# A change to a kernel

A Trainium2 kernel in raw Bass. Each change is traced through the code before it is run; then its result is given, and at the end why.

## The inputs

From the reference program:

~~~python
kernel_name = 'mk_conv_seq_d2_conv_nchw256_8c8d96'
~~~

The reference program's inputs, by name, type and shape:

~~~text
x: float32 [4, 256, 64, 64]
L0_conv_w1: float32 [128, 256, 7, 7]
L0_conv_b1: float32 [128]
L0_conv_w2: float32 [49, 128, 1, 1]
L0_conv_b2: float32 [49]
L1_conv_w1: float32 [64, 256, 1, 1]
L1_conv_g1: float32 [64]
L1_conv_b1: float32 [64]
L1_conv_w2: float32 [64, 64, 3, 3]
L1_conv_g2: float32 [64]
L1_conv_b2: float32 [64]
L1_conv_w3: float32 [256, 64, 1, 1]
L1_conv_g3: float32 [256]
L1_conv_b3: float32 [256]
~~~

## The kernel

This version passes the check below. Parts that the changes do not touch are left out, as marked.

~~~python
from contextlib import ExitStack
import numpy as np
import concourse.bass as bass
from concourse import mybir
F32 = mybir.dt.float32
F32R = mybir.dt.float32r
ALU = mybir.AluOpType
ACT = mybir.ActivationFunctionType
AX_X = mybir.AxisListType.X
P = 128
B, C, H, W = 4, 256, 64, 64
CB = C // P
K = 7
KK = K * K
KP = KK - 1
# ... lines 16 to 20 left out
PAD = K // 2
# ... lines 22 to 28 left out
NF = K * KP
BANK = 10 * KP
# ... lines 31 to 35 left out
DIRECT = {0: 10, 3: 12, 4: 11}
PART, WHOLE = 0, 1
SUMS = {3: [(PART, 0, 4.0, 2, 0), (PART, 1, 4.0, 3, 1), (WHOLE, 0, 2.0, 1, 0),
# ... lines 39 to 43 left out
WHOLES = [t[1] for v in (3, 6) for t in SUMS[v] if t[0] == WHOLE]
MADE = {3: len(SUMS[3]), 6: len(SUMS[3]) + len(SUMS[6])}
WHOLE_AT = [n + 1 for n, t in enumerate(SUMS[3] + SUMS[6]) if t[0] == WHOLE]
ORDER = [(TWO, 0), (ONE, 0), (MINUS, 0), (TWO, 1), (ONE, 1), (MINUS, 1), (HALF1, 0), (MHALF, 0), (HALF1, 1), (MHALF, 1),
# ... lines 48 to 51 left out
CHUNKS = len(ORDER)
NCHUNK = PAIRS * CHUNKS
# ... lines 54 to 57 left out
SLOTS = CHUNKS // 2
# ... lines 59 to 70 left out
def chunk_of(k):
    s, c = divmod(k, CHUNKS)
    return s, order_of(s)[c][0], order_of(s)[c][1]
def chunk_at(s, point, cb):
    return CHUNKS * s + order_of(s).index((point, cb))
def order_of(s):
    return ORDER if s else FIRST
def bank_of(s, point):
    if s == 0:
        return FIRST_BANKS[point]
    return 3 if (s, point) == (1, HALF1) else BANKS[point]
BY_POOL = (ONE, MINUS)
def signals(k):
    mine = chunk_of(k)[1] in BY_POOL
    return sum((chunk_of(i)[1] in BY_POOL) == mine for i in range(k + 1))
(C_ONE, C_SUM, C_DIFF, C_TWO), C_HALF, C_MHALF, C_ZERO, C_INF, COMBOS = range(4), 7, 11, 15, 16, 17
def build(nc, x, w1, b1, w2, b2, v1, g1, c1, v2, g2, c2, v3, g3, c3, out):
    bands = nc.dram_tensor("bands", (2 * BANDS,), F32, kind="Internal").ap()
    x1_dram = nc.dram_tensor("x1_dram", (STEPS, CB, P, SPX), F32, kind="Internal").ap()
    y1_dram = nc.dram_tensor("y1_dram", (STEPS, MID1, SPX), F32, kind="Internal").ap()
    top = ExitStack()
    with top:
        def sem(name):
            return top.enter_context(nc.semaphore(name))
        def sb(stack, name, shape, dt=F32):
# ... lines 96 to 103 stand in the diff
        stats1 = sb(top, "stats1", [MID1, 2 * STEPS, 6])
        bn = sb(top, "bn", [P, 8])
        l0 = ExitStack()
        w_hi = sb(l0, "w_hi", [P, CB, NW, NF], F32R)
        w_lo = sb(l0, "w_lo", [P, CB, NW, NF], F32R)
        ring = sb(l0, "ring", [P, RING, 2, SIG], F32R)
        xbuf = sb(l0, "xbuf", [P, XBUFS, XLEN])
        l0e = ExitStack()
        gap = sb(l0e, "gap", [P, C])
        raw2 = sb(l0e, "raw2", [P, 4, PXB])
        l0e.close()
        pairs2 = sb(l0, "pairs2", [P, 4 * 8 * JN * 4])
        whole = sb(l0, "whole", [P, TBUFS, SIG])
        l0r = ExitStack()
        v1pack = sb(l0r, "v1pack", [P, CB, P], F32R)
        bias = sb(l0r, "bias", [P, BANK])
        wide = sb(l0r, "wide", [P, 4, 4, K * SW])
        up = sb(l0r, "up", [P, 4, 3 * KP])
        dn = sb(l0r, "dn", [P, 4, 3 * KP])
        edge = sb(l0r, "edge", [P, 8])
        inside = sb(l0r, "inside", [P, 4, K])
        smx = sb(l0r, "smx", [P, 3, 16])
        w2T = sb(l0r, "w2T", [P, KP])
        l0a = ExitStack()
        w1raw = sb(l0a, "w1raw", [P, CB, P, KK])
        wf = sb(l0a, "wf", [P, K, NF])
# ... lines 130 to 136 left out
        b2row = sb(l0a, "b2row", [1, KP])
# ... lines 138 to 162 left out
        sums = sb(l1, "sums", [P, 8])
# ... lines 164 to 206 left out
        prep_pe, prep_dve = sem("prep_pe"), sem("prep_dve")
        weff_done, whi_done, wf_done, wlo_done = sem("weff_done"), sem("whi_done"), sem("wf_done"), sem("wlo_done")
        v1_hi_done, v1_lo_done = sem("v1_hi_done"), sem("v1_lo_done")
        wmade, wsum_hi_done, wsum_lo_done = sem("wmade"), sem("wsum_hi_done"), sem("wsum_lo_done")
        stage_zero, product_done, staged = sem("stage_zero"), sem("product_done"), sem("staged")
# ... lines 212 to 270 left out
        def last_unit(t):
            return max(i for i, (h, tt) in enumerate(UNITS) if tt == t)
# ... lines 273 to 310 left out
        def hT_bank(k):
            return ps[:, (0, 1, 4, 5)[k % 4], :]
        def f_banks(m):
            at = (0, 4, 6, 2)[m % 4]
            return ps[:, at:at + 2, :]
# ... lines 316 to 323 left out
        def psX(g, h):
            return [ps[:, 0, :], ps[:, 1, :]] if second(g, h) else [ps[:, 3, :], ps[:, 4, :]]
# ... lines 326 to 357 left out
        turn_of = {t[0:3]: n for n, t in enumerate(turns)}
# ... lines 359 to 366 left out
        def turn_bank(kind, g, i):
            return ps[:, turn_bank_at(kind, g, i), :]
# ... lines 369 to 376 left out
                    eng.wait_ge(xT_lo_done, x_count(gb, ib))
                else:
                    eng.wait_ge(y1_done, 2 * gb + ib + 1)
            else:
                if g >= DRAIN - 1:
                    eng.wait_ge(comb_done, COMBOS * PAIRS)
            return turn_bank(kind, g, i)
        PIECES = [(0, 0, HR + 1), (1, 0, HR + 1), (0, HR + 1, SH), (1, HR + 1, SH)] + [(i, 0, SH) for i in range(2, 8)]
        def h1_part(h1, i, a, r0, r1):
            return h1[64 * a:64 * a + 64, i // 2, i % 2, a + r0:a + r1, 1:SW + 1]
        def y_part(i, a, r0, r1):
            return y[64 * a:64 * a + 64, i, r0 * SW:r1 * SW].rearrange("p (r c) -> p r c", c=SW)
        C2_ORDER = [0, 2, 1, 3] + list(range(4, 16))
        def store_out(sp, u):
            n, cb = u // 2, u % 2
            for h in range(2):
                sp.wait_ge(f_out, 4 * u + 2 * h + 2)
                sp.dma_start(out[n, cb * P:(cb + 1) * P, 32 * h:32 * h + 32, :],
                             out_place(u)[:, 32 * h:32 * h + 32, :]).then_inc(out_stored, 16)
        def v2_of(rows, ty):
            at = (ty % 2) * 3 * MID1
            return psR[ty // 2][rows, at:at + 3 * MID1].rearrange("p (t m) -> p t m", m=MID1)
        def v2_blocks(v):
            even, odd = slice(0, MID1), slice(MID1, P)
# ... lines 401 to 406 stand in the diff
            return t.rearrange("p (t m) -> p t m", m=KP)
        def column_ps(i):
            return psW[i % 4][:, 0:64 * K].rearrange("p (t m) -> p t m", m=64)[:, :, 0:KP]
        def load_w1(eng, i):
            kb, lo, hi = W1_PARTS[i]
            eng.dma_start(w1raw[:, kb, lo:hi, :].rearrange("p c t -> p (c t)"),
                          w1[:, kb * P + lo:kb * P + hi, :, :].rearrange("o c u v -> o (c u v)")
                          ).then_inc(w1_loaded[i], 16)
        @block.sync
        def _(sp):
            def load_x(i):
                if i >= 2 * PAIRS:
                    return
                n, a, cb = i // 4, (i // 2) % 2, i % 2
                if i >= XBUFS:
                    k = chunk_at((i - XBUFS) // 2, INF, (i - XBUFS) % 2)
                    sp.wait_ge(sig_dve, signals(k))
                src = x[n, cb * P:(cb + 1) * P].rearrange("p (r a) w -> p r a w", a=2)[:, :, a, :]
                sp.dma_start(xflat(i)[:, 0:SH * XC].rearrange("p (r c) -> p r c", c=XC)[:, :, 2 * PAD:2 * PAD + W], src
                             ).then_inc(x_loaded[i % XBUFS], 16)
            sp.dma_start(w2raw[:, :], w2.rearrange("k o a b -> k (o a b)")).then_inc(w2_loaded, 16)
            sp.dma_start(v1raw[:, :], v1.rearrange("m c a b -> m (c a b)")).then_inc(small_loaded, 16)
            sp.dma_start(b1s[:, :], b1.rearrange("(p a) -> p a", a=1)).then_inc(small_loaded, 16)
            sp.dma_start(b2raw[:, :], b2.rearrange("(a k) -> a k", a=1)).then_inc(small_loaded, 16)
# ... lines 431 to 437 left out
            size = P * 16 * K * SW
# ... lines 439 to 441 left out
            for g in range(2):
                for i, t in enumerate((g1, c1, g2, c2)):
                    sp.dma_start(bn[64 * g:64 * g + 64, i:i + 1], t.rearrange("(p a) -> p a", a=1)).then_inc(bn_loaded, 16)
            for i, t in enumerate((g3, c3)):
# ... lines 446 to 467 left out
            def spill(s, first):
# ... lines 469 to 472 left out
                sp.dma_start(up[0:P - 2, cols, :], logit[2:P, cols, 0:3 * KP]).then_inc(spilled, 16)
                sp.dma_start(dn[2:P, cols, :], logit[0:P - 2, cols, BANK - 3 * KP:BANK]).then_inc(spilled, 16)
            def scatter(s, b):
# ... lines 476 to 479 left out
                n = (K - 1) * SW + K
# ... lines 481 to 591 left out
        def _(pool):
# ... lines 593 to 607 left out
            for i, off in enumerate((0, 64, -64)):
# ... lines 609 to 622 left out
            def sig_lo(k):
                pool.wait_ge(sig_hi_done, k + 1)
                pool.tensor_tensor(split(k, 1), positions(whole[:, k % TBUFS, :], 0, 2), split(k, 0).bitcast(F32), ALU.subtract
                                   ).then_inc(sig_lo_done, 1)
            def c_of(i):
                pool.wait_ge(b_done, i + 1)
                n = SH * XC // 2
                for j in range(2):
                    if j:
                        pool.wait_ge(c_done, 2 * i + j)
                    a, b = (xflat(i)[:, o + n * j:o + n * (j + 1)] for o in (0, 4))
                    pool.tensor_tensor(a, b, a, ALU.subtract).then_inc(c_done, 1)
            def pads(i):
                s, cb = divmod(i, 2)
                if i + XBUFS >= 2 * PAIRS:
                    return
                pool.wait_ge(sig_dve, signals(chunk_at(s, INF, cb)))
                pool.memset(xflat(i)[:, 0:2 * PAD], 0.0).then_inc(pads_done, 1)
                pool.memset(xflat(i)[:, XC - 2:XC - 2 + (SH - 1) * XC].rearrange("p (r c) -> p r c", c=XC)[:, :, 0:8], 0.0).then_inc(pads_done, 1)
                pool.memset(xflat(i)[:, SH * XC - 2:XLEN], 0.0).then_inc(pads_done, 1)
            def slot(k):
                if 0 < k < NCHUNK - RING + 2:
                    sig_lo(k + RING - 2)
                if 0 < k < NCHUNK - RING + 1:
                    signal(k + RING - 1)
                for i in range(2 * PAIRS):
                    if i >= EARLY and k == chunk_at(i // 2, TWO, i % 2) - RING + 4:
# ... lines 650 to 657 stand in the diff
            sig_lo(3)
            signal(4)
            for k in range(NCHUNK):
                slot(k)
            pool.wait_ge(chunk_done, NCHUNK)
            pool.wait_ge(sig_lo_done, NCHUNK)
            for t in (v2_hi, v2_lo, v3_hi, v3_lo):
                pool.memset(t[:, :, :].bitcast(F32), 0.0).then_inc(corners, 1)
            pool.wait_ge(corners, 4)
            pool.wait_ge(unit_done, len(UNITS) * STEPS)
            pool.wait_ge(y_done, 2 * STEPS)
            done = 0
            for t in (h1_hi, h1_lo):
                if t is h1_lo:
                    pool.wait_ge(x1_stored[1], 16 * STEPS)
                    pool.wait_ge(y1_stored[1], 16 * STEPS // 2)
                    pool.wait_ge(y1_stat, 2 * STEPS)
                for a, e in ((1, 0), (0, SH)):
                    if done:
                        pool.wait_ge(borders, done)
                    pool.memset(t[64 * a:64 * a + 64, :, :, e, 1:SW + 1].bitcast(F32), 0.0).then_inc(borders, 1)
                    done += 1
                pool.wait_ge(borders, done)
                for e in (0, SW + 1):
# ... lines 682 to 685 left out
            for i in range(8):
                pool.wait_ge(centered, 2 * i + 2)
                pool.tensor_tensor(h2_lo[:, i, :], y[:, i, :], h2_hi[:, i, :].bitcast(F32), ALU.subtract
                                   ).then_inc(h2_lo_done, 1)
        @block.scalar
        def _(act):
            def copy(dst, src):
                return act.activation(dst, src, ACT.Copy)
            for i in range(2):
                load_w1(act, i)
            act.wait_ge(prep_pe, 3)
            for kb in range(CB):
                copy(v1pack[:, kb, 0:MID1], psXT[:, kb * MID1:(kb + 1) * MID1]).then_inc(v1_hi_done, 1)
            act.wait_ge(consts, 11)
            def sig_hi(k):
                made(act, k)
                if k >= RING:
                    act.wait_ge(chunk_done, k - RING + 1)
                copy(split(k, 0), positions(whole[:, k % TBUFS, :], 0, 2)).then_inc(sig_hi_done, 1)
            def whole_hi(i):
                cb, j = divmod(i, len(WHOLES))
                act.wait_ge(wmade, MADE[6] * cb + WHOLE_AT[j])
                copy(w_hi[:, cb, WHOLES[j], :], wsum[:, i % 3, :]).then_inc(wsum_hi_done, 1)
            def stage_copy(i):
# ... lines 710 to 720 stand in the diff
                if cb:
                    act.wait_ge(wmade, MADE[3] if v <= 3 else MADE[6])
# ... lines 723 to 746 stand in the diff
                    act.wait_ge(y_done, before_half(g, h))
                for cb in range(CB):
                    copy(x1_of(g, h)[1][:, cb, :], psX(g, h)[cb]).then_inc(x1_hi_done, 1)
            def x_out(g, h):
                if g >= DRAIN:
                    act.wait_ge(x1_stored[h], 16 * g)
                elif h == 1 and g < DRAIN - 1:
                    act.wait_ge(x1_stored[0], 16 * (g + 1))
                elif h == 0 and g:
                    act.wait_ge(x1_stored[1], 16 * g)
                for cb in range(CB):
                    if late(g, h):
                        act.wait_ge(x1_lo_done, 4 * g + 2 * h + cb + 1)
                    copy(x1_of(g, h)[0][:, cb, :], psX(g, h)[cb]).then_inc(x1_done, 1)
                act.wait_ge(x1_done, 4 * g + 2 * h + 2)
                act.dma_start(x1_dram[g][:, :, h * HALF:(h + 1) * HALF].rearrange("b p e -> p b e"),
                              x1_of(g, h)[0][:, :, :]).then_inc(x1_stored[h], 16)
            def xT(g, pt):
                act.wait_ge(xt_done, x_count(g, pt))
                wait_xT(act, g, pt)
                copy(xT_pair(g, pt)[0], turn_bank("x", g, pt).rearrange("p (t c) -> p t c", c=C)).then_inc(xT_hi_done, 1)
            def bandhi(g, t):
                act.wait_ge(bt_done, NT * g + t + 1)
                wait_slot(act, g, t)
                lo, hi = band_cols(t)
                copy(by_fours(band_at(g, t)[0][:, band_rows(t), :]), window_of(turn_bank("band", g, t)[:, lo:hi])).then_inc(band_hi_done, 1)
            def yhalf(g, h):
# ... lines 774 to 778 left out
                copy(y1_of(g)[:, h, :], turn_bank("proj", g, h)[MID1:P, :]).then_inc(yhalf_done, 1)
# ... lines 780 to 821 left out
            def half(q):
                conv, first, image, tail, coming, soft = schedule(q)
                for part in range(2 * SLOTS + 1):
# ... lines 825 to 834 left out
                    if part % 2 and conv is not None and 1 < first + part // 2 < NCHUNK - RING + 2:
                        sig_hi(first + part // 2 + RING - 2)
# ... lines 837 to 852 left out
            def prepare(parts):
                act.wait_ge(corners, 4)
                act.wait_ge(vt_done, 2)
                for a in parts:
                    rows = slice(64 * a, 64 * a + 64)
                    for dst, ty in v2_blocks(v2_hi)[3 * a:3 * a + 3]:
                        copy(dst, v2_of(rows, ty)).then_inc(v_hi_done, 1)
                    copy(v3_hi[rows, a, :], psR[1][rows, C:2 * C]).then_inc(v_hi_done, 1)
                    copy(vT[rows, :], psR[1][rows, C:2 * C]).then_inc(vT_done, 1)
# ... lines 862 to 877 left out
            for n, (i, r0, r1) in enumerate(PIECES):
# ... lines 879 to 884 left out
                for a in range(2):
                    copy(h1_part(h1_hi, i, a, r0, r1), y_part(i, a, r0, r1)).then_inc(h1_hi_done, 1)
            act.wait_ge(h1_lo_done, 2 * len(PIECES))
            for n, k in enumerate(C2_ORDER):
                act.wait_ge(c2_done, n + 1)
                copy(y[:, k // 2, (k % 2) * HALF:(k % 2 + 1) * HALF], ps[:, k % 8, :]).then_inc(c2_copied, 1)
            def hT_hi(k):
# ... lines 892 to 894 left out
                copy(hT[:, k % 2, :, 0:P], hT_bank(k).rearrange("p (t c) -> p t c", c=P)).then_inc(hT_hi_done, 1)
            root(2, BN2_ROOT)
            act.wait_ge(bn_dve, BN2_END)
            for i in range(8):
                if i == 0:
                    act.wait_ge(c2_copied, 16)
                act.activation(y[:, i, :], y[:, i, :], ACT.Relu, bias=shift[:, 1:2], scale=scale[:, 1:2],
                               accum_out=sums[:, i:i + 1]).then_inc(relu2, 1)
                if i:
                    for k in (2 * i - 2, 2 * i - 1):
                        hT_hi(k)
            for k in (14, 15):
                hT_hi(k)
            root(3, BN3_ROOT)
            act.wait_ge(bn_dve, BN3_END)
            for u in range(8):
                cb = u % 2
                if u == 0:
                    act.wait_ge(hT_ps, 16)
                    act.wait_ge(h2_lo_done, 8)
                else:
                    act.wait_ge(f_out, 4 * u)
                for k in range(4):
                    h, a = divmod(k, 2)
                    act.wait_ge(f_added, 4 * u + k + 1)
                    act.activation(out_place(u)[:, 32 * h + a:32 * h + 32:2, :].rearrange("p r (c b) -> p b r c", b=2),
                                   x1_place(u)[:, 2 * a:2 * a + 2, h * HALF:(h + 1) * HALF].rearrange("p b (r c) -> p b r c", c=SW),
                                   ACT.Relu, bias=shift[:, 2 + cb:3 + cb]).then_inc(f_out, 1)
        @block.tensor
        def _(pe):
            def mm3(dst, l_hi, l_lo, r_hi_, r_lo_, first, last, **kw):
                pe.matmul(dst, l_hi, r_hi_, start=first, stop=False, **kw)
                pe.matmul(dst, l_hi, r_lo_, start=False, stop=False, **kw)
# ... lines 928 to 937 stand in the diff
            def turned(i):
                pe.wait_ge(staged, i + 1)
                if i >= 4:
                    pe.wait_ge(wf_done, i - 3)
                    if (i - 4) % K in DIRECT:
                        pe.wait_ge(wlo_done, len(DIRECT) * ((i - 4) // K) + sorted(DIRECT).index((i - 4) % K) + 1)
                for t in range(4):
                    n = 64 + KP if t else KP
                    mm = pe.transpose(psW[i % 4][:, P * (3 - t):P * (3 - t) + n], stage(i)[0:n, P * t:P * t + P], ident[0:n, 0:n])
                mm.then_inc(weff_done, 1)
            pe.wait_ge(masked, 1)
            pe.wait_ge(w2_loaded, 16)
# ... lines 950 to 957 stand in the diff
                pe.transpose(psXT[:, kb * MID1:(kb + 1) * MID1], v1raw[:, kb * P:(kb + 1) * P],
                             ident[0:MID1, 0:MID1]).then_inc(prep_pe, 1)
            pe.wait_ge(prep_dve, 3)
# ... lines 961 to 984 stand in the diff
                            pe.wait_ge(wf_done, CB * K)
                            pe.wait_ge(wlo_done, CB * len(DIRECT))
                        if point == ZERO:
                            pe.wait_ge(v1_lo_done, CB)
                    elif cb == 0 and s == 1:
                        before = {TWO: comb(0, C_HALF - 1), ONE: comb(0, C_ONE), MINUS: comb(0, C_DIFF), HALF1: comb(0, C_MHALF - 1),
                                  MHALF: comb(1, C_DIFF), ZERO: comb(1, C_HALF - 1), INF: comb(1, C_ONE)}
                        pe.wait_ge(comb_done, before[point])
                    elif cb == 0:
                        if point in (TWO, ONE, MINUS):
                            pe.wait_ge(comb_done, comb(s - 1, {TWO: C_ZERO, ONE: C_INF, MINUS: C_ZERO - 1}[point]))
                        else:
                            pe.wait_ge(comb_done, comb(s, {HALF1: C_ONE, MHALF: C_DIFF, ZERO: C_HALF - 1, INF: C_MHALF - 1}[point]))
                todo = [(q, rho) for q in range(len(taps)) for rho in range(4)]
                cut = len(todo) // 2
                for q, rho in todo[:cut] if part == 0 else todo[cut:]:
                    at = 16 * (JN * rho + q)
                    hi, lo = (ring[:, k % RING, i, at:at + P] for i in range(2))
                    w = taps[q]
                    mm = mm3(ps[:, bank_of(s, point), KP * rho:KP * rho + NF], hi, lo, w_hi[:, cb, w, :], w_lo[:, cb, w, :],
                             (cb, q, rho) == (0, 0, 0), (cb, q, rho) == (CB - 1, len(taps) - 1, 3), skip_group_check=True)
                if part == 1:
                    mm.then_inc(chunk_done, 1)
# ... lines 1008 to 1057 left out
            def proj(g, h):
                bank = take_bank(pe, "proj", g, h)
                for cb in range(CB):
                    pe.wait_ge(x1_hi_done, 4 * g + 2 * h + cb + 1)
                    pe.wait_ge(x1_lo_done, 4 * g + 2 * h + cb + 1)
                    for j, r in enumerate(x1_of(g, h)[1:3]):
# ... lines 1064 to 1111 left out
                    unit(g, 7)
                    x_T(g + 1, 0)
                    unit(g, 8)
                    proj(g, 0)
                    band_T(g + 1, 0)
                    unit(g, 9)
                    band_T(g + 1, 1)
                    x_T(g + 1, 1)
                else:
                    x_T(g + 1, 0)
                    unit(g, 7)
                    proj(g, 0)
                    band_T(g + 1, 0)
                    unit(g, 8)
                    band_T(g + 1, 1)
                    unit(g, 9)
                    x_T(g + 1, 1)
            def half(q):
                conv, first, image, tail, coming, soft = schedule(q)
                for part in range(2 * SLOTS + 1):
                    if part == 5 and tail is not None:
                        proj(tail, 1)
                    if image is not None:
                        for i in image_parts(q, part):
# ... lines 1136 to 1141 stand in the diff
                unit(g, 1)
                band_T(g, 3)
                proj(g - 1, 1)
                if g > DRAIN:
                    x_T(g, 2)
                unit(g, 2)
                band_T(g, 4)
                unit(g, 3)
                band_T(g, 5)
                if g > DRAIN:
                    x_T(g, 3)
                unit(g, 4)
                band_T(g, 6)
                unit(g, 5)
                band_T(g, 7)
                unit(g, 6)
                between(g)
            def prepare():
                pe.wait_ge(v_loaded, 16 * 4)
                pe.wait_ge(x1_lo_done, 4 * STEPS - 2)
                pe.wait_ge(x1_done, 4 * STEPS - 2)
                for k in range(2):
                    for t in range(6 - 3 * k):
                        mm = pe.transpose(psR[k][:, t * MID1:(t + 1) * MID1], v2raw[0:MID1, :, 6 * k + t::9],
# ... lines 1166 to 1176 left out
            def average(k, col):
                pe.wait_ge(bn_dve, k)
                pe.matmul(ps[:, 7, 0:1], gavg[:, :], mv[:, col:col + 1], start=True, stop=True).then_inc(bn_pe, 1)
            pe.wait_ge(bn_dve, BN1_STAT)
            pe.matmul(ps[:, 7, 0:2], gavg[0:MID1, :], mv[0:MID1, 0:2], start=True, stop=True).then_inc(bn_pe, 1)
            pe.wait_ge(band_lo_done, NT * STEPS)
            spare = [b for b in (turn_bank_at("band", STEPS - 1, t) for t in (NT - 1, NT - 2)) if b != 7][0]
            for i in range(14):
                pe.matmul(ps[:, spare, 0:P], ident[:, :], ident[:, :], start=True, stop=True)
# ... lines 1186 to 1189 left out
            for k in C2_ORDER:
                n1, b, h = k // 4, (k // 2) % 2, k % 2
                if k >= 8:
                    pe.wait_ge(c2_copied, C2_ORDER.index(k - 8) + 1)
                taps = sorted(range(6), key=lambda t: (b + t % 3 - 1) % 2)
                for i, t in enumerate(taps):
# ... lines 1196 to 1202 left out
                    mm = mm3(ps[:, k % 8, :], v2_hi[:, t, :], v2_lo[:, t, :],
# ... lines 1204 to 1206 left out
            def warm(count):
                for i in range(count):
                    pe.matmul(ps[:, 3, :], v2_hi[:, 0, :], v2_hi[:, 0:4, :].rearrange("p t m -> p (t m)"), start=True, stop=True)
# ... lines 1210 to 1214 left out
            def hT_of(k):
                i, h = divmod(k, 2)
# ... lines 1217 to 1223 left out
            def gram(k):
                pe.wait_ge(hT_hi_done, k + 1)
                pe.wait_ge(hT_lo_done, k + 1)
                for t in range(4):
                    mm = pe.matmul(ps[:, 2, 0:2 * P], hT[:, k % 2, t, 0:P], hT[:, k % 2, t, :], start=(k, t) == (0, 0), stop=(k, t) == (15, 3))
# ... lines 1229 to 1238 left out
                if m == 3:
                    pe.wait_ge(bn_dve, BN3_READ)
                elif m >= 4:
                    pe.wait_ge(f_added, m - 3)
                for b in range(2):
                    sub = 2 * n + b
                    pe.wait_ge(centered, 2 * sub + 2)
                    pe.wait_ge(h2_lo_done, sub + 1)
                    mm = mm3(f_banks(m)[:, b, :], v3_hi[:, a, cb * P:(cb + 1) * P], v3_lo[:, a, cb * P:(cb + 1) * P],
                             h2_hi[:, sub, h * HALF:(h + 1) * HALF], h2_lo[:, sub, h * HALF:(h + 1) * HALF], True, True)
                mm.then_inc(f_done, 1)
            last(0)
            pe.wait_ge(bn_dve, BN3_COV)
            pe.wait_ge(vT_done, 2)
            pe.matmul(ps[:, 3, 0:C], cov[:, :], vT[:, :], start=True, stop=True).then_inc(quad_ps, 1)
            last(1)
            pe.wait_ge(bn_dve, BN3_QUAD)
            for cb in range(CB):
                pe.matmul(ps[:, 3, C + 2 * cb:C + 2 * cb + 2], vT[:, cb * P:(cb + 1) * P], gm[:, 0:2], start=True, stop=True)
                mm = pe.matmul(ps[:, 3, C + 4 + cb:C + 5 + cb], quad[:, cb * P:(cb + 1) * P], gm[:, 15:16], start=True, stop=True)
            mm.then_inc(sums_ps, 1)
            for m in range(2, 32):
                last(m)
        @block.vector
# ... lines 1263 to 1270 stand in the diff
            minus(w2T[:, :], psU[:, 1:KK], edge[:, 6:7].to_broadcast([P, KP])).then_inc(prep_dve, 1)
            dve.wait_ge(consts, 11)
            dve.wait_ge(small_loaded, 48)
            dve.tensor_copy(b1bc[:, :], b1s[:, 0:1].to_broadcast([P, P])).then_inc(prep_dve, 1)
            minus(b2row[:, :], b2raw[:, 1:KK], b2raw[:, 0:1].to_broadcast([1, KP])).then_inc(prep_dve, 1)
            for i, cols in enumerate((ident[:, 14::16], ident[:, 0::16], ident[:, 0:16], ident[:, P - 16:P],
                                      ident[:, 15::16], ident[:, 1::16])):
                dve.tensor_reduce(edge[:, i:i + 1], cols, AX_X, ALU.add).then_inc(edge_done, 1)
            dve.wait_ge(edge_done, 7)
            dve.tensor_tensor(edge[:, 0:2], edge[:, 0:2], edge[:, 4:6], ALU.add).then_inc(edge_done, 1)
            dve.wait_ge(edge_done, 8)
            dve.tensor_scalar(edge[:, 0:4], edge[:, 0:4], -1.0, 1.0, ALU.mult, ALU.add).then_inc(edge_done, 1)
            dve.wait_ge(edge_done, 9)
            for f in range(4):
                if f < PAD:
                    dve.tensor_copy(inside[:, f, 0:PAD - f], edge[:, 2:3].to_broadcast([P, PAD - f])).then_inc(edge_done, 1)
                if f:
                    dve.tensor_copy(inside[:, f, K - f:K], edge[:, 3:4].to_broadcast([P, f])).then_inc(edge_done, 1)
            dve.wait_ge(edge_done, 15)
            dve.wait_ge(v1_hi_done, 2)
            for kb in range(CB):
                minus(v1pack[:, kb, MID1:P], psXT[:, kb * MID1:(kb + 1) * MID1],
                      v1pack[:, kb, 0:MID1].bitcast(F32)).then_inc(v1_lo_done, 1)
            dve.wait_ge(prep_pe, 4)
            dve.tensor_copy(bias[:, 3 * KP:7 * KP].rearrange("p (r k) -> p r k", k=KP),
                            psB.unsqueeze(1).to_broadcast([P, 4, KP])).then_inc(prep_dve, 1)
            counted = [0]
            def filter_op(out, factor, a, b):
                if counted[0]:
                    dve.wait_ge(wmade, counted[0])
                dve.scalar_tensor_tensor(out=out, in0=a, scalar=factor, in1=b, op0=ALU.mult, op1=ALU.add).then_inc(wmade, 1)
                counted[0] += 1
            def direct_lo(cb, v):
                w, i = DIRECT[v], K * cb + v
                dve.wait_ge(whi_done, len(DIRECT) * cb + sorted(DIRECT).index(v) + 1)
                dve.wait_ge(wf_done, i + 1)
                minus(taps_of(w_lo[:, cb, w, :]), column_ps(i), taps_of(w_hi[:, cb, w, :]).bitcast(F32)).then_inc(wlo_done, 1)
            def filter_lo(i):
                cb, j = divmod(i, len(WHOLES))
                w = WHOLES[j]
                dve.wait_ge(wsum_hi_done, i + 1)
                minus(w_lo[:, cb, w, :], wsum[:, i % 3, :], w_hi[:, cb, w, :].bitcast(F32)).then_inc(wsum_lo_done, 1)
            def filters(cb, v):
                dve.wait_ge(wf_done, K * cb + v + 1)
# ... lines 1315 to 1321 stand in the diff
                        continue
                    j = WHOLES.index(to)
                    i = len(WHOLES) * cb + j
                    if i >= 3:
                        dve.wait_ge(wsum_lo_done, i - 2)
                    filter_op(wsum[:, i % 3, :], factor, wf[:, 5, :] if a is None else wpart[:, a, :], wpart[:, b, :])
                    if j:
                        filter_lo(i - 1)
                if v == 6:
                    filter_lo(len(WHOLES) * cb + len(WHOLES) - 1)
            def signal(k):
                s, point, cb = chunk_of(k)
                i = 2 * s + cb
                if point in BY_POOL:
                    return
                if k >= TBUFS:
                    dve.wait_ge(sig_lo_done, k - TBUFS + 1)
                dst = whole[:, k % TBUFS, :].rearrange("p (m b) -> p m b", b=2)
                at = [every_fourth(xflat(i), t) for t in range(6)]
                def make(factor, a, b, done):
                    dve.scalar_tensor_tensor(out=dst, in0=a, scalar=factor, in1=b, op0=ALU.mult, op1=ALU.add).then_inc(done, 1)
                if point == TWO:
                    dve.wait_ge(x_loaded[i % XBUFS], 16 * (i // XBUFS + 1))
                    if i >= XBUFS:
# ... lines 1346 to 1353 left out
            def a_of(i):
                s, cb = divmod(i, 2)
                dve.wait_ge(sig_dve, signals(chunk_at(s, TWO, cb)))
                n = 2 * (SH * XC // 2 + 2)
                flat = xflat(i)
                dve.scalar_tensor_tensor(out=flat[:, 0:n], in0=flat[:, 0:n], scalar=-2.0, in1=flat[:, 2:n + 2],
                                         op0=ALU.mult, op1=ALU.add).then_inc(a_done, 1)
            def b_of(i):
                dve.wait_ge(a_done, i + 1)
                if i:
                    dve.wait_ge(sig_pool, signals(chunk_at((i - 1) // 2, MINUS, (i - 1) % 2)))
                a, b = (xflat(i)[:, o:o + SH * XC].rearrange("p (m c) -> p m c", c=8)[:, :, 0:4] for o in (2, 6))
                dve.scalar_tensor_tensor(out=pairs2.rearrange("p (m c) -> p m c", c=4), in0=a, scalar=-0.25, in1=b,
                                         op0=ALU.mult, op1=ALU.add).then_inc(b_done, 1)
            def c_of(i):
                dve.wait_ge(b_done, i + 1)
                a, b = (xflat(i)[:, o:o + SH * XC] for o in (0, 4))
                minus(a, b, a).then_inc(c_done, 2)
            def signal_slot(k):
                if 0 < k < NCHUNK - RING + 1:
                    signal(k + RING - 1)
            for i in range(CB * K):
                cb, v = divmod(i, K)
                if v == 3 or i == 0:
                    direct_lo(cb, v)
                if v in (3, 6):
# ... lines 1380 to 1388 stand in the diff
                    signal(4)
            def bank(i):
                return ps[:, i, 0:BANK]
            def combine(s, i):
                point = (ONE, MINUS, MINUS, TWO, TWO, TWO, TWO, HALF1, HALF1, HALF1, HALF1, MHALF, MHALF, MHALF, MHALF, ZERO, INF)[i]
                dve.wait_ge(chunk_done, chunk_at(s, point, CB - 1) + 1)
                if s or i:
                    dve.wait_ge(comb_done, COMBOS * s + i)
                if i == C_ONE and s:
                    dve.wait_ge(probs_done, s)
                if i == C_TWO and s:
                    dve.wait_ge(sub_done, s)
                m = bank(bank_of(s, point))
                if i < C_TWO:
                    dst, src, factor = {C_ONE: (me[:, :], bias[:, :], -2 / 3), C_SUM: (mo[:, :], me[:, :], -2 / 9),
                                        C_DIFF: (me[:, :], me[:, :], 2 / 9)}[i]
                elif i < C_HALF:
                    y = i - C_TWO
                    dst, src, factor = logit[:, y, :], (me if y % 2 else mo)[:, :], 2 / 45 * 2 ** y
                else:
                    y, factor = ((i - C_HALF, 16 / 9 / 2 ** (i - C_HALF)) if i < C_MHALF else
                                 (i - C_MHALF, 16 / 15 / (-2) ** (i - C_MHALF)) if i < C_ZERO else
                                 (0, -2.0) if i == C_ZERO else (3, 1.0))
                    dst = src = logit[:, y, :]
# ... lines 1413 to 1416 left out
            def softmax_add(s):
                dve.wait_ge(spilled, 64 * (s + 1))
                dve.wait_ge(comb_done, COMBOS * (s + 1))
                for i, (t, r0) in enumerate(((up, 4), (dn, 3))):
                    part = logit[:, :, r0 * KP:(r0 + 3) * KP]
# ... lines 1422 to 1425 left out
            def softmax_max(s):
                dve.wait_ge(add_done, 2 * s + 2)
                lg = logit[:, :, 3 * KP:7 * KP].rearrange("p w (r k) -> p w r k", k=KP)
# ... lines 1429 to 1434 left out
                minus(probs[:, :, :, 1:KK], lg, m.unsqueeze(3).to_broadcast([P, 4, 4, KP])).then_inc(sub_done, 1)
            def softmax_end(s):
# ... lines 1437 to 1442 left out
                part = me[:, 0:16 * K].rearrange("p (w r v) -> p w r v", r=4, v=K)
                dve.tensor_tensor(part, m[:, 1].unsqueeze(3).to_broadcast([P, 4, 4, K]),
                                  inside[:, :, :].unsqueeze(2).to_broadcast([P, 4, 4, K]), ALU.mult).then_inc(norm_done, 1)
# ... lines 1446 to 1449 left out
                dve.tensor_tensor(wide.rearrange("p w r (u c) -> p (w r) u c", c=SW)[:, :, :, 0:K],
                                  probs.rearrange("p w r (u v) -> p (w r) u v", v=K),
                                  me[:, 0:16 * K].rearrange("p (m v) -> p m v", v=K).unsqueeze(2).to_broadcast([P, 16, K, K]),
# ... lines 1453 to 1476 left out
            def image_part(image, part):
                if part in (1, 3, 5):
                    bandlo(image, part // 2)
                if part in (2, 6, 9):
                    xT(image, (2, 6, 9).index(part))
# ... lines 1482 to 1601 left out
            def norm(i, pes):
                link(dve.bn_aggr(mv[:, 0:2], stats[:, :, :].rearrange("p k e -> p (k e)")))
                dve.wait_ge(bn_pe, pes)
                link(dve.tensor_copy(mv[:, 2:3], ps[:, 7, 0:1]))
# ... lines 1606 to 1609 left out
                link(dve.tensor_copy(mv[:, 5:6], ps[:, 7, 0:1]))
# ... lines 1611 to 1619 left out
            link(dve.tensor_scalar(mv[:, 2:4], ps[:, 7, 0:2], 2.0, None, ALU.mult))
# ... lines 1621 to 1625 left out
            for n, (i, r0, r1) in enumerate(PIECES):
# ... lines 1627 to 1629 left out
            for n, k in enumerate(C2_ORDER):
# ... lines 1631 to 1643 left out
            link(dve.tensor_reduce(gm[:, 3:4], sums[:, :], AX_X, ALU.add))
# ... lines 1645 to 1650 left out
            for a in range(2):
                rows = slice(64 * a, 64 * a + 64)
                link(dve.tensor_copy(cov[rows, 64 * a:64 * a + 64], ps[rows, 2, 64 * a:64 * a + 64]))
            for a in range(2):
                rows, cols = slice(64 * a, 64 * a + 64), slice(64 * a, 64 * a + 64)
                part = cov[rows, cols]
                link(dve.scalar_tensor_tensor(out=part, in0=ps[rows, 2, P + 64 * a:P + 64 * a + 64], scalar=2.0, in1=part,
                                              op0=ALU.mult, op1=ALU.add))
            dve.wait_ge(quad_ps, 1)
            link(dve.tensor_tensor(quad[:, :], ps[:, 3, 0:C], vT[:, :], ALU.mult))
            dve.wait_ge(sums_ps, 1)
            link(dve.tensor_copy(gm[:, 4:10], ps[:, 3, C:C + 6]))
# ... lines 1663 to 1692 left out
~~~

## The check

Each version is built for the chip and then run in the instruction-level simulator with its race detector on. The run must end, and the outputs must be finite and agree with the reference within bounds. A version can fail by a data race, a semaphore race, a deadlock, NaN or inf, wrong values, a read of memory that it has not written, or a refusal by the build. The simulator fills memory that was never written with NaN and refuses most reads of bytes that still belong to an earlier tile.

## Change 1, to the kernel above

~~~diff
--- before.py
+++ after.py
@@ -96,8 +96,7 @@
             return stack.enter_context(nc.sbuf_tensor(name, shape, dt))
         ps = top.enter_context(nc.psum_tensor("ps", [P, 8, 512], F32))
         psR = [ps[:, 3, :], ps[:, 4, :]]
-        psXT, psB, psU = ps[:, 5, 0:P], ps[:, 0, 0:KP], ps[:, 7, :]
-        psS = [ps[:, 1, :], ps[:, 2, :]]
+        psXT, psB, psU = ps[:, 6, 0:P], ps[:, 6, P:P + KP], ps[:, 7, :]
         psW = [ps[:, 3, :], ps[:, 4, :], ps[:, 7, :], ps[:, 6, :]]
         ident = sb(top, "ident", [P, P])
         gavg = sb(top, "gavg", [P, P])
@@ -401,6 +400,12 @@
             return [(v[even, 0:3, even], 1), (v[even, 0:3, odd], 0), (v[even, 3:6, odd], 2),
                     (v[odd, 0:3, even], 0), (v[odd, 3:6, even], 2), (v[odd, 3:6, odd], 1)]
         W1_PARTS = [(0, 0, MID0 // 2), (0, MID0 // 2, MID0), (1, 0, MID0)]
+        STAGE_BANKS = [1, 2, 5, 0, 1, 2, 5, 1, 2, 1, 5, 2, 5, 5]
+        def stage_ps(i):
+            return ps[:, STAGE_BANKS[i], :]
+        def stage_before(i):
+            users = [j for j in range(i) if STAGE_BANKS[j] == STAGE_BANKS[i]]
+            return users[-1] + 1 if users else 0
         def stage(i):
             return (up, dn)[i % 2].rearrange("p w e -> p (w e)")[:, 0:4 * P]
         def taps_of(t):
@@ -650,8 +655,8 @@
                         c_of(i)
                     if k == chunk_at(i // 2, INF, i % 2) - RING + 2:
                         pads(i)
+            sig_lo(0)
             signal(1)
-            sig_lo(0)
             signal(2)
             sig_lo(1)
             sig_lo(2)
@@ -710,11 +715,9 @@
                 act.wait_ge(product_done, i + 1)
                 if i >= 2:
                     act.wait_ge(weff_done, i - 1)
-                copy(stage(i)[0:64 + KP, :], psS[i % 2][0:64 + KP, :]).then_inc(staged, 1)
+                copy(stage(i)[0:64 + KP, :], stage_ps(i)[0:64 + KP, :]).then_inc(staged, 1)
             def column(i):
                 cb, v = divmod(i, K)
-                if i + 1 < CB * K:
-                    stage_copy(i + 1)
                 act.wait_ge(weff_done, i + 1)
                 if v in DIRECT:
                     copy(taps_of(w_hi[:, cb, DIRECT[v], :]), column_ps(i)).then_inc(whi_done, 1)
@@ -723,24 +726,39 @@
                 copy(taps_of(wf[:, v, :]), column_ps(i)).then_inc(wf_done, 1)
             stage_copy(0)
             for i in range(CB * K):
-                cb, v = divmod(i, K)
-                if not K <= i < K + 3:
-                    column(i)
-                if i == 3:
+                if i <= K:
+                    stage_copy(i + 1)
+                if i >= K + 2:
+                    stage_copy(i)
+                column(i)
+                if i == 1:
                     sig_hi(0)
-                if (cb, v) == (0, 6):
+                if i == 4:
+                    for j in range(3):
+                        whole_hi(j)
+                if i == 5:
+                    for j in range(3, 5):
+                        whole_hi(j)
+                if i == K:
+                    whole_hi(5)
+                if i == K + 1:
+                    whole_hi(6)
                     sig_hi(1)
-                if v in (4, 5):
-                    for j in range(3 * (v - 4), min(3 * (v - 3), 5)):
-                        whole_hi(len(WHOLES) * cb + j)
-                if (cb, v) in ((1, 0), (1, 2), (1, 3)):
-                    sig_hi((2, None, 3, 4)[v])
-                if v == 6:
-                    for j in range(5, 10):
-                        if cb == 0 and j in (5, 7):
-                            for ahead in (K, K + 1) if j == 5 else (K + 2,):
-                                column(ahead)
-                        whole_hi(len(WHOLES) * cb + j)
+                    for j in range(7, 10):
+                        whole_hi(j)
+                    sig_hi(2)
+                if i == K + 2:
+                    sig_hi(3)
+                if i == K + 3:
+                    sig_hi(4)
+                if i == K + 4:
+                    for j in range(10, 13):
+                        whole_hi(j)
+                if i == K + 5:
+                    for j in range(13, 15):
+                        whole_hi(j)
+            for j in range(15, 20):
+                whole_hi(j)
             def x_hi(g, h):
                 act.wait_ge(unit_done, len(UNITS) * g + (5 if h == 0 else 10))
                 if before_half(g, h):
@@ -928,10 +946,10 @@
                 return pe.matmul(dst, l_lo, r_hi_, start=False, stop=last, **kw)
             def product(i, lo, hi):
                 kb, v = divmod(i, K)
-                if i >= 2:
-                    pe.wait_ge(staged, i - 1)
+                if stage_before(i):
+                    pe.wait_ge(staged, stage_before(i))
                 for e in range(2):
-                    to = psS[i % 2][64 * e:64 * e + KP, P * e:4 * P].rearrange("p (t c) -> p t c", c=P)
+                    to = stage_ps(i)[64 * e:64 * e + KP, P * e:4 * P].rearrange("p (t c) -> p t c", c=P)
                     mm = pe.matmul(to[:, :, lo:hi], w2T[:, :],
                                    w1raw[:, kb, lo:hi, v + K * e:KK:2 * K].rearrange("m c t -> m t c"), start=True, stop=True)
                 return mm
@@ -950,8 +968,8 @@
             pe.transpose(psU[:, 0:KK], w2raw[:, :], ident[0:KK, 0:KK]).then_inc(prep_pe, 1)
             pe.wait_ge(prep_dve, 1)
             pe.wait_ge(w1_loaded[0], 16)
-            pe.wait_ge(stage_zero, 2)
-            for i in range(2):
+            pe.wait_ge(stage_zero, 4)
+            for i in range(4):
                 product(i, 0, P // 2)
             pe.wait_ge(small_loaded, 48)
             for kb in range(CB):
@@ -961,24 +979,34 @@
             pe.matmul(psB, b1bc[:, :], w2T[:, :], start=True, stop=False)
             pe.matmul(psB, ones[:, :], b2row[:, :], start=False, stop=True).then_inc(prep_pe, 1)
             pe.wait_ge(w1_loaded[1], 16)
-            for i in range(2):
-                product(i, P // 2, P).then_inc(product_done, 1)
-            turned(0)
-            pe.wait_ge(prep_dve, 4)
-            for i in range(2, CB * K):
+            for i in range(K + 2):
                 if i == K:
                     pe.wait_ge(w1_loaded[2], 16)
-                product(i, 0, P).then_inc(product_done, 1)
-                turned(i - 1)
-            turned(CB * K - 1)
+                product(i, P // 2 if i < 4 else 0, P).then_inc(product_done, 1)
+                if i == 4:
+                    pe.wait_ge(prep_dve, 4)
+                    pe.wait_ge(v1_lo_done, CB)
+                if i:
+                    turned(i - 1)
+            turned(K + 1)
+            def late_columns(part):
+                i = K + 1 + part
+                if part > 1:
+                    turned(i - 1)
+                if i < CB * K:
+                    product(i, 0, P).then_inc(product_done, 1)
             def conv_part(k, part):
                 s, point, cb = chunk_of(k)
                 taps = TAPS[point]
                 if part == 0:
-                    if k in (0, CHUNKS // 2):
-                        pe.wait_ge(wlo_done, len(DIRECT) * (cb + 1))
-                        pe.wait_ge(wsum_hi_done, len(WHOLES) * (cb + 1))
-                        pe.wait_ge(wsum_lo_done, len(WHOLES) * (cb + 1))
+                    if s == 0:
+                        direct = [n + 1 for n, v in enumerate(sorted(DIRECT)) if DIRECT[v] in taps]
+                        sums = [WHOLES.index(w) + 1 for w in taps if w in WHOLES]
+                        if direct:
+                            pe.wait_ge(wlo_done, len(DIRECT) * cb + max(direct))
+                        if sums:
+                            pe.wait_ge(wsum_hi_done, len(WHOLES) * cb + max(sums))
+                            pe.wait_ge(wsum_lo_done, len(WHOLES) * cb + max(sums))
                     pe.wait_ge(sig_lo_done, k + 1)
                     if cb == 0 and s == 0:
                         if point in (HALF1, MHALF, INF):
@@ -1136,6 +1164,8 @@
                             image_part(image, i)
                     if conv is not None and part < 2 * SLOTS:
                         conv_part(first + part // 2, part % 2)
+                    if q == 0 and part < CB * K - K - 1:
+                        late_columns(part + 1)
             def drain(g):
                 unit(g, 0)
                 band_T(g, 2)
@@ -1263,8 +1293,8 @@
         def _(dve):
             def minus(dst, a, b):
                 return dve.tensor_tensor(dst, a, b, ALU.subtract)
-            for t in psS:
-                dve.memset(t, 0.0).then_inc(stage_zero, 1)
+            for i in range(4):
+                dve.memset(stage_ps(i), 0.0).then_inc(stage_zero, 1)
             dve.wait_ge(prep_pe, 1)
             dve.tensor_copy(edge[:, 6:7], psU[:, 0:1]).then_inc(edge_done, 1)
             dve.wait_ge(edge_done, 1)
@@ -1315,7 +1345,7 @@
                 for n, (kind, to, factor, a, b) in enumerate(SUMS[v]):
                     if (v, n) == (3, 5):
                         direct_lo(cb, 4)
-                    if (cb, v, n) == (0, 6, 1):
+                    if (cb, v, n) == (0, 6, 3):
                         direct_lo(1, 0)
                     if kind == PART:
                         filter_op(wpart[:, to, :], factor, wf[:, a, :], wf[:, b, :])
@@ -1380,9 +1410,9 @@
                     filters(cb, v)
                 if (cb, v) == (0, 0):
                     signal(0)
-                if (cb, v) == (0, 3):
                     a_of(0)
                     b_of(0)
+                if (cb, v) == (0, 6):
                     c_of(0)
                 if (cb, v) == (1, 0):
                     signal(3)
~~~

### Trace

1. The hunks, in order.
- Hunk 1: `psS` goes; `psXT` moves from bank 5 to bank 6 columns 0:128, `psB` from bank 0 to bank 6 columns 128:176 (KP = 48). Bank 6 is also `psW[3]`.
- Hunk 2: adds `STAGE_BANKS` (14 entries over banks 0, 1, 2, 5), `stage_ps`, `stage_before`.
- Hunk 3: Pool swaps `sig_lo(0)` ahead of `signal(1)`.
- Hunk 4: `stage_copy` reads `stage_ps(i)`; its call leaves `column`.
- Hunk 5: new ACT order of `stage_copy`, `column`, `sig_hi`, `whole_hi`.
- Hunk 6: `product` waits on `staged >= stage_before(i)` and writes `stage_ps(i)`.
- Hunk 7: four half products after `stage_zero >= 4`.
- Hunk 8: PE runs products 0..8 and `turned(0..8)`; adds `late_columns`; narrower `wlo_done`, `wsum_hi_done`, `wsum_lo_done` waits in `conv_part`.
- Hunk 9: `late_columns(1..6)` called between conv parts when q == 0.
- Hunk 10: DVE memsets banks 1, 2, 5, 0.
- Hunk 11: `direct_lo(1, 0)` moves from n = 1 to n = 3.
- Hunk 12: `a_of(0)`, `b_of(0)` move to (0, 0), `c_of(0)` to (0, 6).

2. Bank 6, the new sharing. PE writes `psXT` by two transposes (`prep_pe` = 2, 3), then waits `prep_dve >= 3` and issues `pe.matmul(psB, b1bc, w2T, start=True)` and a second matmul (`prep_pe` = 4). ACT runs `act.wait_ge(prep_pe, 3)` and then `copy(v1pack[:, kb, 0:MID1], psXT[...])`, a read of bank 6. Does anything order the ACT reads against the `psB` matmuls? `prep_dve` = 3 is reached by `w2T`, `b1bc` and `b2row` on DVE, which wait only on `prep_pe >= 1`, `consts` and `small_loaded`; none follows `v1_hi_done`. Between the transposes and the `psB` matmuls PE has only that wait. The ACT copies wait for `prep_pe >= 3`, not 4. So a PE write and an ACT read of bank 6 are unordered, on disjoint columns.

3. Do partitions separate them? `psB` is `ps[:, 6, P:P + KP]`, all 128 partitions, and `psXT[:, ...]` is read on all 128. Every quadrant is shared. The Trainium skill, page "PSUM — Partial Sum Buffer", states that two different engines on one bank and quadrant collide even on disjoint columns, with wrong reads and status 1004, and that PSUM must be guarded by bank and quadrant, not by address. Before the change the two regions sat in banks 5 and 0, which made the missing wait harmless. Now it is a bank conflict.

4. The DVE reads of `psXT`. `minus(v1pack[:, kb, MID1:P], psXT[...], ...)` follows `dve.wait_ge(v1_hi_done, 2)`, so it is ordered after ACT, but `dve.wait_ge(prep_pe, 4)` stands after these two subtractions. They too are unordered with the `psB` matmuls: a second pair on bank 6. The `psB` read itself follows `prep_pe >= 4` and `v1_hi_done >= 2`, which orders it. The `start=True` on `psB` clears written-bits of bank 6, not data, so `psXT` values survive.

5. Bank 6 as `psW[3]`. `turned(3)` is called at loop trip i = 4, after `prep_dve >= 4` (bias copy out of `psB`) and `v1_lo_done >= CB`; the latter follows both ACT reads. That reuse is guarded. These two waits cover `turned(3)` only and come after the `psB` matmuls, so step 2 stays open.

6. Stage banks and `stage_before`. Products 0..3 use banks 1, 2, 5, 0 with no `staged` wait, after four memsets (`stage_zero >= 4`). Product 4 (bank 1) waits `staged >= 1`, 5 waits 2, 6 waits 3, 7 (bank 1) waits 5, 8 (bank 2) waits 6, 9 (bank 1) waits 8, 10 (bank 5) waits 7, 11 (bank 2) waits 9, 12 (bank 5) waits 11, 13 (bank 5) waits 13. Each value is the copy of the previous user. Rows 48:64 and columns 0:128 of rows 64:112, which products never write but `stage_copy` reads, were zeroed by the memsets in all four banks. The second halves of products 0..3 use `start=True`, which clears bits only, and nothing accumulates.

7. ACT and PE progress. ACT calls `stage_copy(0)`, then `stage_copy(i + 1)` for i = 0..7 (copies 1..8), none at i = 8, then `stage_copy(i)` for i = 9..13: 14 copies in order. `stage_copy(8)` needs `product_done >= 9` and `weff_done >= 7`; PE issues product 8 after `turned(6)`, so both arrive. `turned(8)` needs `staged >= 9`, `wf_done >= 5`, and since (8 - 4) % 7 = 4, `wlo_done >= 3`, given by `direct_lo(0, 4)` inside `filters(0, 3)`, which needs `column(4)`. `late_columns(1)` issues product 9; parts 2..5 issue `turned(9..12)` and products 10..13; part 6 issues `turned(13)` alone. Product 13 waits `staged >= 13`, already met by `turned(12)`. No cycle shows among these lines.

8. Late products beside the convolution. Products 9..13 write banks 1, 5, 2, 5, 5 and `turned(9..13)` writes banks 4, 7, 6, 3, 4 while conv parts 0..5 (chunks 0..2) accumulate in `bank_of(0, point)`. `FIRST`, `FIRST_BANKS` and `TAPS` are left out, so a clash cannot be traced. If a chunk had written a stage bank first, the zeroed cells of step 6 would be spoiled; the printed lines do not decide this.

9. Narrower `conv_part` waits. For s == 0 each chunk waits for the highest direct and summed filter among its own taps for its `cb`, which covers the `w_hi`/`w_lo` slices it reads. Chunk 0 needs cb = 0 filters only if `FIRST` starts with cb = 0; ACT issues `whole_hi(0..9)` by i = 8, before `stage_copy(9)` needs product 9. `sig_hi(1)` and `sig_hi(2)` also come at i = 8, and `sig_hi(3)` after `column(9)`, which needs `late_columns(2)` in chunk 0. Consistent for the early chunks.

10. `direct_lo(1, 0)` at n = 3 of `filters(0, 6)` needs `whi_done >= 4` and `wf_done >= 8`, from `column(7)`. That column waits `wmade >= MADE[3]`, long met, and precedes `whole_hi(5)` on ACT. `SUMS` is partly left out, so the full DVE interleaving is not traced.

11. Pool swap and `a_of`/`b_of`/`c_of`. `sig_lo(0)` needs `sig_hi(0)`, now at ACT i = 1, needing only DVE `signal(0)`. `a_of(0)` waits `sig_dve` for chunk (0, TWO, 0), `b_of(0)` waits `a_done`, `c_of(0)` waits `b_done`; the relative order is kept and each carries its own wait. Pool's `signal` body is left out.

12. Weighing. The counts of `staged`, `product_done` and `weff_done` close, and the reuse of bank 6 by `turned(3)` is guarded. The unordered pairs of steps 2 to 4, the `psB` matmuls against the ACT and DVE reads of `psXT` in bank 6, exist on every schedule and arise in the prologue, before any convolution. The bank clashes of step 8 are only possible and come later. The forecast is a data race reported as a PSUM bank conflict on bank 6.

Verdict before the run: it fails with a data race (chance of passing: 14 in 100).

### Result

The version failed with a data race.

~~~text
PsumBankConflict: PSUM bank conflict (core 0): PE WRITE(ps) and the earlier Activation READ(ps) both use PSUM bank 6, partitions 0-31, and nothing orders them: the earlier instruction is Activation instruction #4 and engine PE is only synchronized with Activation instructions through #0.
Prior Instruction I-1157 : ACT Activation out=[dt.float32r@v1pack_set+128:[[256, 128], [1, 64]]] in=[dt.float32@ps_set+3136:[[4096, 128], [1, 64]], 0, 1, 0] func=ActivationFunctionType.Copy  update:S[v1_hi_done]++1
Current Instruction I-2842 :  PE Matmult wait:S[prep_dve]>=3 out=[dt.float32@ps_set+3200:[[4096, 128], [1, 48]]] in=[dt.float32@w2T_set:[[48, 128], [1, 48]], dt.float32@b1bc_set:[[128, 128], [1, 128]]] start_tensor_calc=True stop_tensor_calc=False tile_size=(128, 128) tile_position=(0, 0) 
~~~

## Trying a fix

Steps 2 and 4 found it. The message's Activation read at `ps_set+3136` is the second `psXT` copy, and PE's write at `+3200` the first `psB` matmul. Waiting for `v1_lo_done` there covers the ACT copies and DVE subtractions together.

~~~diff
--- before.py
+++ after.py
@@ -977,4 +977,5 @@
                              ident[0:MID1, 0:MID1]).then_inc(prep_pe, 1)
             pe.wait_ge(prep_dve, 3)
+            pe.wait_ge(v1_lo_done, CB)
             pe.matmul(psB, b1bc[:, :], w2T[:, :], start=True, stop=False)
             pe.matmul(psB, ones[:, :], b2row[:, :], start=False, stop=True).then_inc(prep_pe, 1)
~~~

DVE raises `v1_lo_done` to CB only after `v1_hi_done >= 2`, so both sets of `psXT` reads precede the `psB` matmuls. No cycle forms: those subtractions stand before `dve.wait_ge(prep_pe, 4)`, and ACT needs only `prep_pe >= 3`. No count changes. The remaining risk is a hidden fault in the late products or filter schedule, whose `FIRST`, `FIRST_BANKS` and `SUMS` are partly or wholly left out. A pass is likely. Chance of passing: 80 in 100.

The patched version passed the check.

The run passes with `psB` still in bank 6, and the added wait puts every DVE and ACT read of `psXT` before those matmuls. The patch cures the fault and was not run on a chip. It gives up letting the `psB` matmuls, and the PE work queued behind them, go ahead of the `psXT` reads. The wait on `v1_lo_done` at `i == 4` is now redundant. The forecast's "hidden fault" did not appear.

## Why change 1 failed

The deciding rule is in the Trainium skill, page "PSUM — Partial Sum Buffer": two engines in one bank and quadrant at the same time collide whatever their columns. In the original kernel the same lines were safe because `psXT` and `psB` sat in banks 5 and 0. By that page an overlap on a chip gives status 1004 and can give wrong reads into `v1pack` (not run).

The trace in hindsight. Step 2 decided it, and step 3 supplied the bank and quadrant rule. Step 2's list of DVE waits leaves out `dve.wait_ge(edge_done, 1)`, a wait on DVE's own copy, which does not alter the finding. Step 5's "cover `turned(3)` only" is too narrow: the two waits hold for all later PE work, `turned(7)` and `turned(11)` in bank 6 included, though they do come after the `psB` matmuls. The DVE pair of step 4 is not in the message; in the patched version the wait on `v1_lo_done` orders it too. Steps 8 to 11 rested at least partly on left-out lines (`FIRST`, `FIRST_BANKS`, `TAPS`, part of `SUMS`, Pool's `signal`). The patched version keeps those lines and the stage banks unchanged and passed, which settles those doubts for the simulator only.

To carry over. When a change moves a PSUM region into a bank that another region occupies, list every engine's access to that bank and find what orders any two accesses by different engines that share a quadrant, even on disjoint columns and even when both only read. Then check the bank's next reuse against the last read of the moved region.
